# A change to a kernel

A Trainium2 kernel in raw Bass. Each change is traced through the code before it is run; then its result is given, and at the end why.

## The inputs

From the reference program:

~~~python
kernel_name = 'mk_macaron_d1_jaxref_r8_30e8dd'
_drawn_inputs = setup_inputs
def setup_inputs(seed: int=0):
    np.random.seed(seed)
    _w = jnp.asarray
    def _L0_attn_setup():
        import jax, jax.numpy as jnp
        import numpy as np
        B, T, D = (4, 256, 128)
        NUM_HEADS, HEAD_DIM = (16, 64)
        ROPE_THETA = 10000.0
        def precompute_freqs_cis(dim, max_seq_len, theta=10000.0):
            inv_freq = 1.0 / theta ** (jnp.arange(0, dim, 2, dtype=jnp.float32) / dim)
            freqs = jnp.outer(jnp.arange(max_seq_len, dtype=jnp.float32), inv_freq)
            return (jnp.cos(freqs), jnp.sin(freqs))
        def apply_rotary_emb(x, cos, sin):
            c = cos[None, None, :, :]
            s = sin[None, None, :, :]
            x1, x2 = jnp.split(x.astype(jnp.float32), 2, axis=-1)
            return jnp.concatenate([x1 * c - x2 * s, x1 * s + x2 * c], axis=-1).astype(x.dtype)
        key = jax.random.key(seed)
        ks = jax.random.split(key, 5)
        scale = 1.0 / np.sqrt(D)
        return {'x': jax.random.normal(ks[0], (B, T, D), dtype=jnp.float32), 'wq': jax.random.normal(ks[1], (NUM_HEADS * HEAD_DIM, D), dtype=jnp.float32) * scale, 'wk': jax.random.normal(ks[2], (NUM_HEADS * HEAD_DIM, D), dtype=jnp.float32) * scale, 'wv': jax.random.normal(ks[3], (NUM_HEADS * HEAD_DIM, D), dtype=jnp.float32) * scale, 'wo': jax.random.normal(ks[4], (D, NUM_HEADS * HEAD_DIM), dtype=jnp.float32) * scale}
    _L0_attn_in = _L0_attn_setup()
    def _L0_ffn_setup():
        import jax, jax.numpy as jnp
        import numpy as np
        DIM = 128
        HIDDEN = 384
        SCALE = 1.0 / 127.0
        def _dequant(w_int, dtype):
            return w_int.astype(dtype) * jnp.asarray(SCALE, dtype)
        key = jax.random.key(seed)
        k_x, k_g, k_u, k_d = jax.random.split(key, 4)
        x = jax.random.normal(k_x, (4, 256, DIM), dtype=jnp.float32)
        w_gate = jax.random.randint(k_g, (HIDDEN, DIM), -127, 128, dtype=jnp.int32)
        w_up = jax.random.randint(k_u, (HIDDEN, DIM), -127, 128, dtype=jnp.int32)
        w_down = jax.random.randint(k_d, (DIM, HIDDEN), -127, 128, dtype=jnp.int32)
        return {'x': x, 'w_gate': w_gate, 'w_up': w_up, 'w_down': w_down}
    _L0_ffn_in = _L0_ffn_setup()
    _d = {'L0_attn_x': _L0_attn_in['x'], 'L0_attn_wq': _L0_attn_in['wq'], 'L0_attn_wk': _L0_attn_in['wk'], 'L0_attn_wv': _L0_attn_in['wv'], 'L0_attn_wo': _L0_attn_in['wo'], 'L0_ffn_w_gate': _L0_ffn_in['w_gate'], 'L0_ffn_w_up': _L0_ffn_in['w_up'], 'L0_ffn_w_down': _L0_ffn_in['w_down']}
    _x0 = _d['L0_attn_x']
    _d['L0_attn_x'] = jax.random.normal(jax.random.fold_in(jax.random.key(seed), 1), (4, 1024, 128), dtype=_x0.dtype)
    del _x0
    return _d
def setup_inputs(seed=0):
    import zlib
    import numpy as np
    out = dict(_drawn_inputs(seed))
    spreads = {}
    factors = {'L0_attn_wq': 8.0, 'L0_attn_wk': 8.0, 'L0_attn_wv': 8.0, 'L0_attn_wo': 8.0}
    for name, (base, spread) in spreads.items():
        noise = np.random.default_rng([zlib.crc32(name.encode()), seed]).standard_normal(out[name].shape)
        drawn = base * np.exp(spread * noise) if base else spread * noise
        out[name] = jnp.asarray(drawn.astype(out[name].dtype))
    for name, factor in factors.items():
        out[name] = (out[name] * factor).astype(out[name].dtype)
    return out
~~~

## The kernel

This version passes the check below. Parts that the changes do not touch are left out, as marked.

~~~python
import concourse.bass as bass
from concourse import mybir
from contextlib import ExitStack
F32 = mybir.dt.float32
F32R = mybir.dt.float32r
BF16 = mybir.dt.bfloat16
INT32 = mybir.dt.int32
ACT = mybir.ActivationFunctionType
ALU = mybir.AluOpType
AX = mybir.AxisListType
BATCH, SEQ, DIM = 4, 1024, 128
HEADS, HEAD_DIM, HIDDEN = 16, 64, 384
TOKENS = BATCH * SEQ
ROPE_THETA = 10000.0
EPS = 1e-5
DEQUANT = 1.0 / 127.0
SCORE_SCALE = HEAD_DIM ** -0.5
P = 128
CHUNK = 512
N_CHUNKS = TOKENS // CHUNK
FF_TILES = HIDDEN // P
PAIRS = HEADS // 2
ALL_PAIRS = BATCH * PAIRS
BLOCKS = SEQ // P
HALF = HEAD_DIM // 2
MASKED = -1e30
EXP_AND_LN = "natural_log_exp_and_others"
def some(count):
    return not isinstance(count, int) or count > 0
def settle(engine):
    engine.nop(nofuse=True)
def for_each(engine, count, body):
    body(0)
    if count > 1:
        with engine.Fori(1, count) as i:
            body(i)
def macaron_half(nc, tag, x, x_arrived, x_rest_arrived, weights, mean_of, eps_col, mem_a, mem_b, banks, xn_out, x_out, stored, prefetch):
    (gate_high, gate_low), (up_high, up_low), w_down = weights
    with ExitStack() as ctx:
        def sem(name):
            return ctx.enter_context(nc.semaphore(f"{tag}_{name}"))
        def sb(name, shape, dt=F32):
            return ctx.enter_context(nc.sbuf_tensor(f"{tag}_{name}", shape, dt))
        silu, hidden = [mem_a[:, u, :] for u in (0, 1)], [mem_a[:, u, :] for u in (2, 3)]
        xn_b, centred_b = [mem_a[:, u, :] for u in (4, 5)], [mem_a[:, u, :] for u in (6, 7)]
        centred_a, square_a, square_b, xn_a = (mem_b[:, u, :] for u in range(4))
        rstd_a, rstd_b = sb("rstd_a", [P, CHUNK]), sb("rstd_b", [P, CHUNK])
        xn_high = [sb(f"xn_high{u}", [P, CHUNK], F32R) for u in range(2)]
        xn_low = [sb(f"xn_low{u}", [P, CHUNK], F32R) for u in range(2)]
        gate, up, down, mean, var_a, var_b = banks[0:2], banks[2:4], banks[4], banks[5], banks[6], banks[7]
        mean_a_full, centred_a_done, square_a_done = sem("mean_a_full"), sem("centred_a_done"), sem("square_a_done")
        var_a_full, ln_a_done, rstd_a_done, xn_a_done = sem("var_a_full"), sem("ln_a_done"), sem("rstd_a_done"), sem("xn_a_done")
        high_done, low_done = sem("high_done"), sem("low_done")
        mean_b_full, centred_b_done, square_b_done = sem("mean_b_full"), sem("centred_b_done"), sem("square_b_done")
        var_b_full, ln_b_done, rstd_b_done, xn_b_done = sem("var_b_full"), sem("ln_b_done"), sem("rstd_b_done"), sem("xn_b_done")
        gate_full, up_full, silu_done, hidden_done, down_done = (sem(n) for n in (
            "gate_full", "up_full", "silu_done", "hidden_done", "down_done"))
        x_done = sem("x_done")
        norm_b = xn_out is not None
        K = FF_TILES
        PAIRS_OF_CHUNKS = N_CHUNKS // 2
        def cols(c):
            return bass.ds(c * CHUNK, CHUNK)
        def all_chunks(engine, chunk):
            for u in range(2):
                chunk(0, u, True, False)
# ... lines 67 to 71 left out
        with nc.Block() as block:
            @block.tensor
            def _(pe):
                def mean_a(c):
                    if some(c):
                        pe.wait_ge(centred_a_done, c)
                    nc.tensor.matmul(mean[:], mean_of[:], x[:, cols(c)], start=True, stop=True).then_inc(mean_a_full, 1)
                def variance_a(c):
                    pe.wait_ge(square_a_done, c + 1)
                    if some(c):
                        pe.wait_ge(ln_a_done, c)
                    nc.tensor.matmul(var_a[:], mean_of[:], square_a, start=True, stop=True).then_inc(var_a_full, 1)
                def mean_b(c, a_done):
                    pe.wait_ge(x_done, c + 1)
                    pe.wait_ge(centred_a_done, a_done)
                    nc.tensor.matmul(mean[:], mean_of[:], x[:, cols(c)], start=True, stop=True).then_inc(mean_b_full, 1)
                def variance_b(c):
                    pe.wait_ge(square_b_done, c + 1)
                    if some(c):
                        pe.wait_ge(ln_b_done, c)
                    nc.tensor.matmul(var_b[:], mean_of[:], square_b, start=True, stop=True).then_inc(var_b_full, 1)
                def product(out, high, low, u, k):
                    w = slice(k * P, (k + 1) * P)
# ... lines 95 to 97 left out
                def chunk(i, u, first, last):
# ... lines 99 to 117 left out
                    if not last:
                        if first and u == 0 and x_rest_arrived is not None:
                            pe.wait_ge(x_rest_arrived, 16)
                        if norm_b and not first:
                            pe.wait_ge(centred_b_done, c - 1)
# ... lines 123 to 134 left out
                if x_arrived is not None:
                    pe.wait_ge(x_arrived, 16)
                for c in range(2):
                    mean_a(c)
# ... lines 139 to 145 left out
            def _(act):
# ... lines 147 to 163 left out
                def rstd_of_b(c):
# ... lines 165 to 168 left out
                    act.wait_ge(ln_b_done, c + 1)
                    nc.scalar.activation(rstd_b[:], rstd_b[:], ACT.Exp, scale=-0.5).then_inc(rstd_b_done, 1)
                def chunk(i, u, first, last):
                    c = 2 * i + u
# ... lines 173 to 202 left out
            def _(dve):
                def centre_a(c):
                    dve.wait_ge(mean_a_full, c + 1)
                    if some(c):
                        dve.wait_ge(xn_a_done, c)
                    nc.vector.tensor_tensor(centred_a, x[:, cols(c)], mean[:], ALU.subtract).then_inc(centred_a_done, 1)
                def normalise_a(c, u, first):
                    dve.wait_ge(rstd_a_done, c + 1)
                    if some(c):
                        dve.wait_ge(low_done, c)
                    nc.vector.tensor_tensor(xn_a, centred_a, rstd_a[:], ALU.mult).then_inc(xn_a_done, 1)
                    dve.wait_ge(xn_a_done, c + 1)
                    if not first:
                        dve.wait_ge(up_full, K * (c - 1))
                    nc.vector.tensor_copy(xn_high[u][:], xn_a).then_inc(high_done, 1)
                    dve.wait_ge(high_done, c + 1)
                    nc.vector.tensor_tensor(xn_low[u][:], xn_a, xn_high[u][:].bitcast(F32), ALU.subtract).then_inc(low_done, 1)
                def centre_b(c, u):
                    dve.wait_ge(mean_b_full, c + 1)
                    if some(c - 1):
                        dve.wait_ge(xn_b_done, c - 1)
                    nc.vector.tensor_tensor(centred_b[u], x[:, cols(c)], mean[:], ALU.subtract).then_inc(centred_b_done, 1)
                def chunk(i, u, first, last):
                    c = 2 * i + u
                    def hidden_of(k):
                        n, m = K * c + k, K * u + k
                        dve.wait_ge(silu_done, n + 1)
                        dve.wait_ge(up_full, n + 1)
                        if not (first and m < 2):
                            dve.wait_ge(down_done, n - 1)
                        nc.vector.tensor_tensor(hidden[m % 2], silu[m % 2], up[m % 2][:], ALU.mult).then_inc(hidden_done, 1)
                    hidden_of(0)
                    if not last:
                        centre_a(c + 2)
                    hidden_of(1)
                    hidden_of(2)
                    if norm_b and not (first and u == 0):
                        centre_b(c - 1, 1 - u)
                    dve.wait_ge(down_done, K * (c + 1))
                    nc.vector.scalar_tensor_tensor(out=x[:, cols(c)], in0=down[:], scalar=0.5, in1=x[:, cols(c)],
                                                   op0=ALU.mult, op1=ALU.add).then_inc(x_done, 1)
                    if not last:
                        normalise_a(c + 2, u, False)
                if x_arrived is not None:
                    dve.wait_ge(x_arrived, 16)
                for c in range(2):
                    centre_a(c)
                    normalise_a(c, c, True)
                all_chunks(dve, chunk)
                if norm_b:
                    dve.wait_ge(x_done, N_CHUNKS)
                    centre_b(N_CHUNKS - 1, 1)
            if norm_b:
                @block.gpsimd
                def _(pool):
                    def body(i):
                        for u in range(2):
                            c = 2 * i + u
                            if some(i):
                                pool.wait_ge(stored[u], 16 * i)
                            pool.wait_ge(rstd_b_done, c + 1)
                            nc.gpsimd.tensor_tensor(xn_b[u], centred_b[u], rstd_b[:], ALU.mult).then_inc(xn_b_done, 1)
                    for_each(pool, PAIRS_OF_CHUNKS, body)
            @block.sync
            def _(sp):
                def body(i):
                    for u in range(2):
                        c = 2 * i + u
                        if norm_b:
                            sp.wait_ge(xn_b_done, c + 1)
                            sp.dma_start(xn_out[:, cols(c)], xn_b[u]).then_inc(stored[u], 16)
                        else:
                            sp.wait_ge(x_done, c + 1)
                            sp.dma_start(x_out[:, cols(c)], x[:, cols(c)]).then_inc(stored[u], 16)
                body(0)
                if prefetch is not None:
                    xn_cur, w_cur, w_pairs, loaded = prefetch
                    for u in range(2):
                        sp.wait_ge(stored[u], 16)
                    sp.dma_start(xn_cur[:, 0, :], xn_out[:, 0:SEQ]).then_inc(loaded[0], 16)
                    sp.dma_start(w_cur[:, 0, :], w_pairs[0]).then_inc(loaded[0], 16)
                with sp.Fori(1, PAIRS_OF_CHUNKS) as i:
                    body(i)
                if x_out is not None:
                    for u in range(2):
                        sp.wait_ge(stored[u], 16 * PAIRS_OF_CHUNKS)
def attention(nc, x, xn_dram, xn_stored, w_pairs, wo_pairs, xn_cur, w_cur, loaded, cos, sin, tables_arrived, constants,
              probs_mem, v_stage, banks):
    ones64, tri_mask, ident, ident16, mask16 = constants
    ctx = ExitStack()
    with ctx:
        def sb(name, shape, dt=F32):
            return ctx.enter_context(nc.sbuf_tensor(name, shape, dt))
        def sem(name):
            return ctx.enter_context(nc.semaphore(name))
        wo_cur = sb("wo_cur", [P, 2, DIM])
# ... lines 299 to 319 left out
        max_bank, proj_bank, norm_bank = banks[4:6], banks[6], banks[7]
        ahead_banks = banks[0:4]
# ... lines 322 to 327 left out
        proj_full, proj_free = sem("proj_full"), sem("proj_free")
# ... lines 329 to 336 left out
        STEPS = [(0, j) for j in (0, 1, 3, 2)] + [(1, j) for j in (0, 1, 7, 2, 6, 3, 5, 4)]
        LAST = [3, 11]
        NS = len(STEPS)
        DIAG = [s for s, (c, j) in enumerate(STEPS) if j >= 4 * c]
        SUMS = [s for s, (c, j) in enumerate(STEPS) if (c, j) != (1, 0)]
        MAX_TILES = [(h, i, c) for h in range(2) for i in range(BLOCKS) for c in range(i // 4 + 1)]
        NT = len(MAX_TILES) + 1
        PER_STEP = 3
        LAG = 2
        SLOTS = 4
        N_FILL = 16 * 14
        def first_col(s):
            c, j = STEPS[s]
            return max(0, P * (j - 4 * c))
        def proj_unit(p2, u, n):
            return 12 * p2 + 8 * u + n + 1
        def v_unit(quad, n):
            return 12 * quad + 4 + n + 1
        def sums_through(p, s):
            return len(SUMS) * p + len([t for t in SUMS if t <= s])
        def sums_before(p, s, back):
            return sums_through(p, s - back) if s >= back else sums_through(p - 1, s - back + NS)
        PROJ_AT = {1: 0, 3: 1, 5: 2, 7: 3}
        ROPE_AT = {s + 1: n for s, n in PROJ_AT.items()}
        HIGH_AT = {s + 2: n for s, n in PROJ_AT.items()}
        SPLIT_AT = {s + 3: n for s, n in PROJ_AT.items()}
        V_AT = {(0, 9): 0, (0, 10): 1, (0, 11): 2, (1, 0): 3}
        block = ctx.enter_context(nc.Block())
        @block.tensor
        def _(pe):
            def project(p2, u, n, ahead=False):
                t, c = divmod(n, 2)
                if n == 0:
                    pe.wait_ge(loaded[u], 32 * (p2 + 1))
                freed = proj_unit(p2, u, 0 if ahead else n) - 1
                if some(freed):
                    pe.wait_ge(proj_free, freed)
                nc.tensor.matmul((ahead_banks[n] if ahead else proj_bank)[:], w_cur[:, u, t * P:(t + 1) * P], xn_cur[:, u, c * CHUNK:(c + 1) * CHUNK],
                                 start=True, stop=True).then_inc(proj_full, 1)
            def project_v(quad, n):
                if some(v_unit(quad, n) - 1):
                    pe.wait_ge(proj_free, v_unit(quad, n) - 1)
                for b in range(2):
                    last = nc.tensor.matmul(proj_bank[:, 256 * b:256 * (b + 1)],
                                            xn_cur[:, 0, (2 * n + b) * P:(2 * n + b + 1) * P], w_cur[:, 0, 256:512],
                                            start=True, stop=True)
                last.then_inc(proj_full, 1)
            def max_tile(p, u, k):
                h, i, c = MAX_TILES[k]
                w = CHUNK if c < i // 4 else P * (i % 4 + 1)
                if some(NT * p + k - 1 + (k == 0)):
                    pe.wait_ge(max_free, NT * p + k - 1 + (k == 0))
                rows = slice(HEAD_DIM * h, HEAD_DIM * (h + 1))
                nc.tensor.matmul(max_bank[k % 2][:, 0:w], high[u][0][rows, i * P:(i + 1) * P],
                                 high[u][1][rows, c * CHUNK:c * CHUNK + w], start=True, stop=True).then_inc(max_full, 1)
            def max_to_rows(p):
                pe.wait_ge(max_ready, p + 1)
                pe.wait_ge(max_free, NT * p + NT - 2)
                nc.tensor.matmul(max_bank[0][0:2 * BLOCKS, 0:P], max_all[:], ident[:], start=True, stop=True).then_inc(max_full, 1)
            def score(p, u, s, h):
                c, j = STEPS[s]
# ... lines 398 to 426 left out
            def project_out(p, i, u, c):
                if c == 0:
                    pe.wait_ge(wo_loaded[u], 16 * (i + 1))
                pe.wait_ge(head_done, 2 * p + c + 1)
                pe.wait_ge(norm_free, 4 * p + 2 * c + 1)
                nc.tensor.matmul(norm_bank[:], wo_cur[:, u, :], head_out[:, c, :], start=True, stop=True).then_inc(norm_full, 1)
            def pair(i, u, first, last):
                p = 2 * i + u
                has_prev, has_next, has_next2 = not (first and u == 0), not (last and u == 1), not last
                for s in range(NS):
                    if s == 0:
                        if first:
                            pe.wait_ge(ones_done, 4)
                        pe.wait_ge(filled[u], N_FILL * (i + 1))
                        pe.wait_ge(v_copied[u], 16 * (i + 1))
                    if s == 0 and has_next:
                        pe.wait_ge(split_done, 4 * (p + 2))
                    tiles = [k for k in range(PER_STEP * s, PER_STEP * (s + 1)) if has_next and k < NT - 1]
                    for h in range(2):
                        score(p, u, s, h)
                        if tiles:
                            max_tile(p + 1, 1 - u, tiles.pop(0))
                    if s >= LAG:
                        times_v(p, u, s - LAG)
                    elif has_prev:
                        times_v(p - 1, 1 - u, s - LAG + NS)
                    for k in tiles:
                        max_tile(p + 1, 1 - u, k)
                    if s in PROJ_AT and has_next2:
                        project(i + 1, u, PROJ_AT[s])
                    if s == 2 and has_prev:
                        sum_probs(p - 1, 1)
                    if s == 4 and has_prev:
                        project_out(p - 1, i - 1 + u, 1 - u, 1)
                    if s == 6:
                        sum_probs(p, 0)
                    if s == 8:
                        project_out(p, i, u, 0)
                    if (u, s) in V_AT and has_next2:
                        project_v(i + 1, V_AT[u, s])
                    if s == 8 and has_next:
                        max_to_rows(p + 1)
# ... lines 469 to 538 left out
            def pair(i, u, first, last):
                p = 2 * i + u
                has_prev, has_next2 = not (first and u == 0), not last
                for s in range(NS):
                    for h in range(2):
                        exponentials(p, s, h)
                    if s in HIGH_AT and has_next2:
                        round_high(i + 1, u, HIGH_AT[s])
                    if s in PROJ_AT and has_next2:
                        swap(i + 1, u, PROJ_AT[s])
                    if s == 2 and has_prev:
                        invert(p - 1, 1)
                    if s == 6:
                        invert(p, 0)
                    if (u, s) in V_AT and has_next2:
                        keep_v(i + 1, V_AT[u, s], 16 * (i + 1), 16 * (i + 1))
# ... lines 555 to 573 left out
        def _(dve):
# ... lines 575 to 606 left out
            def join_max(p):
                dve.wait_ge(max_free, NT * p + NT - 1)
                both = max_all[:].rearrange("p (h i) -> p h i", h=2)[:, :, 4:]
                left = max_left[:].rearrange("p (h i) -> p h i", h=2)[:, :, 4:]
                nc.vector.tensor_tensor(both, both, left, ALU.max).then_inc(max_ready, 1)
# ... lines 612 to 623 left out
            def add_to_x(p, batch, c):
                dve.wait_ge(norm_full, 4 * p + 2 * c + 2)
                cols = bass.ds(batch * SEQ + c * CHUNK, CHUNK)
                nc.vector.tensor_tensor(x[:, cols], norm_bank[:], x[:, cols], ALU.add).then_inc(norm_free, 1)
            def pair(i, u, first, last):
                p = 2 * i + u
                has_prev, has_next, has_next2 = not (first and u == 0), not (last and u == 1), not last
                for s in range(NS):
                    if has_next:
                        for k in range(PER_STEP * s, min(PER_STEP * (s + 1), NT - 1)):
                            max_of(p + 1, k)
                    if s == 8 and has_next:
                        join_max(p + 1)
                    if s == 9 and has_next:
                        negate_rows(p + 1, i + u, 1 - u)
                    if s == 3 and has_prev:
                        normalise(p - 1, 1)
                    if s == 7:
                        normalise(p, 0)
                    if s in SPLIT_AT and has_next2:
                        split(i + 1, u, SPLIT_AT[s])
                    if s in ROPE_AT and has_next2:
                        rope(i + 1, u, ROPE_AT[s])
                    if s == 5 and has_prev:
                        add_to_x(p - 1, (2 * i + u - 1) // PAIRS, 1)
                    if s == 9:
                        add_to_x(p, i // (PAIRS // 2), 0)
            def rotate_ahead(u):
# ... lines 652 to 655 left out
                split(0, u, 3, ahead=True)
            dve.wait_ge(tables_arrived, 32)
            rotate_ahead(0)
            for k in range(NT - 1):
# ... lines 660 to 672 left out
        @block.gpsimd
        def _(pool):
            def add_terms(p2, u, n, ahead=False):
                m, b = 4 * (2 * p2 + u) + n, ahead and n % 2
                pool.wait_ge(rope_done, m + 1)
                if some(m - ahead):
                    pool.wait_ge(split_done, m - ahead)
                nc.gpsimd.tensor_tensor(rotated_of[b][:], t_cos_of[b][:], t_sin_of[b][:], ALU.add).then_inc(add_done, 1)
            def add_probs(p, s):
                c, j = STEPS[s]
                x0 = first_col(s)
                if (c, j) == (1, 0):
                    return
                pool.wait_ge(probs_done, 2 * NS * p + 2 * s + 2)
                if j == 0 or (c, j) == (1, 1):
                    if some(4 * (p - 1) + 2 * c + 1):
                        pool.wait_ge(norm_full, 4 * (p - 1) + 2 * c + 1)
                else:
                    pool.wait_ge(sum_step, sums_through(p, s) - 1)
                if (c, j) == (0, 0):
                    settle(pool)
                for h in range(2):
                    new = probs[:, s % SLOTS, h, x0:]
                    acc = psum_p[c][h]
                    if (c, j) == (0, 0):
                        last = nc.gpsimd.tensor_copy(acc[:, 0:P], new[:, 0:P])
                    elif j == 1:
                        last = nc.gpsimd.tensor_tensor(acc[:, x0:], probs[:, (s - 1) % SLOTS, h, x0:], new, ALU.add)
                    else:
                        last = nc.gpsimd.tensor_tensor(acc[:, x0:], acc[:, x0:], new, ALU.add)
                last.then_inc(sum_step, 1)
            def pair(i, u, last):
                p = 2 * i + u
                for s in range(NS):
                    if s in ROPE_AT and not last:
                        add_terms(i + 1, u, ROPE_AT[s])
                    add_probs(p, s)
            for u in range(2):
                for h in range(2):
                    nc.gpsimd.memset(k_l1[u][h][HEAD_DIM:HEAD_DIM + 1, :].bitcast(F32), 1.0).then_inc(ones_done, 1)
            pool.wait_ge(ones_done, 4)
            for u in range(2):
                for n in range(4):
                    add_terms(0, u, n, ahead=True)
            for u in range(2):
                pair(0, u, False)
            with pool.Fori(1, ALL_PAIRS // 2 - 1) as i:
                for u in range(2):
                    pair(i, u, False)
            for u in range(2):
                pair(ALL_PAIRS // 2 - 1, u, True)
        @block.sync
        def _(sp):
            def load(p2, u, batch, w_index):
                sp.dma_start(xn_cur[:, u, :], xn_dram[:, bass.ds(batch * SEQ, SEQ)]).then_inc(loaded[u], 16)
                sp.dma_start(w_cur[:, u, :], w_pairs[w_index]).then_inc(loaded[u], 16)
            def load_wo(u, w_index):
                sp.dma_start(wo_cur[:, u, :], wo_pairs[w_index]).then_inc(wo_loaded[u], 16)
            def fill(p, u):
                (qh, kh), (ql, kl) = high[u], low[u]
                sp.wait_ge(split_done, 4 * p + 4)
                settle(sp)
                if some(2 * NS * (p - 1)):
                    sp.wait_ge(scores_full, 2 * NS * (p - 1))
                for h in range(2):
                    rows = slice(HEAD_DIM * h, HEAD_DIM * (h + 1))
                    for dst, src in ((k_hh[u][h][0:HEAD_DIM, :], kh), (k_hh[u][h][HEAD_DIM:P, :], kh),
                                     (q_hl[u][h][0:HEAD_DIM, :], qh), (q_hl[u][h][HEAD_DIM:P, :], ql),
                                     (k_l1[u][h][0:HEAD_DIM, :], kl), (q_hm[u][h][0:HEAD_DIM, :], qh)):
                        sp.dma_start(dst.bitcast(F32), src[rows, :].bitcast(F32)).then_inc(filled[u], 16)
            def copy_v(p, quad, u):
                sp.wait_ge(proj_free, v_unit(quad, 3))
                settle(sp)
                if some(NS * (p - 1)):
                    sp.wait_ge(out_step, NS * (p - 1))
                sp.dma_start(v_cur[:, u, :, :], v_stage[:, :, u * P:(u + 1) * P]).then_inc(v_copied[u], 16)
            def send_max(p, u):
                sp.wait_ge(max_free, NT * (p + 1))
                for h in range(2):
                    sp.dma_start(q_hm[u][h][HEAD_DIM:HEAD_DIM + 1, :].bitcast(F32),
                                 neg_max_rows[BLOCKS * h:BLOCKS * (h + 1), :].bitcast(F32)).then_inc(filled[u], 16)
            def pair(i, u, first, last):
                p = 2 * i + u
                if not (last and u == 1):
                    fill(p + 1, 1 - u)
                    copy_v(p + 1, i + u, 1 - u)
                    if not (last or (last is None and u == 1)):
                        sp.wait_ge(proj_full, proj_unit(i + 1, u, 0) - 1 if not u else v_unit(i + 1, 3))
                        load(i + 1 + u, 1 - u, (2 * i + u + 3) // PAIRS, (2 * i + u + 3) % PAIRS)
                    if not (first and u == 0):
                        sp.wait_ge(norm_full, 4 * (p - 1) + 4)
                    load_wo(1 - u, (2 * i + u + 1) % PAIRS)
                    send_max(p + 1, 1 - u)
            for u in range(2):
                sp.wait_ge(xn_stored[u], 16 * N_CHUNKS // 2)
            load(0, 1, 0, 1)
            load_wo(0, 0)
            fill(0, 0)
            copy_v(0, 0, 0)
            sp.wait_ge(proj_full, v_unit(0, 3))
            load(1, 0, 0, 2)
            send_max(0, 0)
            for u in range(2):
                pair(0, u, True, False)
            with sp.Fori(1, ALL_PAIRS // 2 - 2) as i:
                for u in range(2):
                    pair(i, u, False, False)
            for u in range(2):
                pair(ALL_PAIRS // 2 - 2, u, False, None)
            for u in range(2):
                pair(ALL_PAIRS // 2 - 1, u, False, True)
def macaron(nc, x_t, w_gate_t, w_up_t, w_down_t, w_pairs, wo_pairs, cos_d, sin_d, y_t):
    xn_dram = nc.dram_tensor("xn_scratch", [P, TOKENS], F32, kind="Internal").ap()
    ctx = ExitStack()
    with ctx:
        def sb(name, shape, dt=F32):
            return ctx.enter_context(nc.sbuf_tensor(name, shape, dt))
        x = sb("x", [P, TOKENS])
        shared_a = sb("shared_a", [P, TOKENS])
        shared_b = sb("shared_b", [P, BLOCKS * 256])
        cos, sin = sb("cos", [P, SEQ]), sb("sin", [P, SEQ])
        split_weights = [[sb(f"w_{n}_{part}", [P, HIDDEN], F32R) for part in ("high", "low")] for n in ("gate", "up")]
        w_down = sb("w_down", [P, FF_TILES, DIM])
        mean_of, eps_col = sb("mean_of", [P, P]), sb("eps_col", [P, 1])
        ones64, tri_mask, ident = sb("ones64", [P, HEAD_DIM]), sb("tri_mask", [P, CHUNK]), sb("ident", [P, P])
        ident16, mask16 = sb("ident16", [P, P], BF16), sb("mask16", [P, P], BF16)
        xn_cur = sb("xn_cur", [P, 2, SEQ])
        w_cur = sb("w_cur", [P, 2, 512])
        banks = [ctx.enter_context(nc.psum_tensor(f"bank{i}", [P, CHUNK], F32)) for i in range(8)]
        def sem(name):
            return ctx.enter_context(nc.semaphore(name))
        x_arrived, x_rest_arrived, tables_arrived = sem("x_arrived"), sem("x_rest_arrived"), sem("tables_arrived")
        loaded = [sem(f"loaded{u}") for u in range(2)]
        xn_stored, x_stored = ([sem(f"{n}_stored{u}") for u in range(2)] for n in ("xn", "x"))
        with ExitStack() as setup:
            w_int = [setup.enter_context(nc.sbuf_tensor(f"w_int{n}", [P, HIDDEN], INT32)) for n in range(3)]
            w_float = [setup.enter_context(nc.sbuf_tensor(f"w_float{n}", [P, HIDDEN], F32)) for n in range(2)]
            arrived = [setup.enter_context(nc.semaphore(f"w_arrived{n}")) for n in range(3)]
            constants = setup.enter_context(nc.semaphore("constants"))
            dequantised, high_done, low_done = (setup.enter_context(nc.semaphore(n)) for n in (
                "dequantised", "w_high_done", "w_low_done"))
            with nc.Block() as block:
                @block.sync
                def _(sp):
                    for n, w in enumerate((w_gate_t, w_up_t, w_down_t)):
                        sp.dma_start(w_int[n][:], w).then_inc(arrived[n], 16)
                        if n == 0:
                            sp.dma_start(x[:, 0:2 * CHUNK], x_t[:, 0:2 * CHUNK]).then_inc(x_arrived, 16)
                    sp.dma_start(x[:, 2 * CHUNK:], x_t[:, 2 * CHUNK:]).then_inc(x_rest_arrived, 16)
                    sp.dma_start(cos[:], cos_d).then_inc(tables_arrived, 16)
                    sp.dma_start(sin[:], sin_d).then_inc(tables_arrived, 16)
                @block.vector
                def _(dve):
                    nc.vector.memset(mean_of[:], 1.0 / DIM).then_inc(constants, 1)
                    nc.vector.memset(eps_col[:], EPS).then_inc(constants, 1)
                    nc.vector.memset(ones64[:], 1.0).then_inc(constants, 1)
                    nc.vector.memset(tri_mask[:], 0.0).then_inc(constants, 1)
                    nc.vector.memset(ident[:], 1.0).then_inc(constants, 1)
                    nc.vector.memset(ident16[:], 1.0).then_inc(constants, 1)
                    nc.vector.memset(mask16[:], 0.0).then_inc(constants, 1)
                    for n in range(2):
                        dve.wait_ge(arrived[n], 16)
                        nc.vector.tensor_scalar(w_float[n][:], w_int[n][:], DEQUANT, None, ALU.mult).then_inc(dequantised, 1)
                        dve.wait_ge(dequantised, n + 1)
                        high, low = split_weights[n]
                        nc.vector.tensor_copy(high[:], w_float[n][:]).then_inc(high_done, 1)
                        dve.wait_ge(high_done, n + 1)
                        nc.vector.tensor_tensor(low[:], w_float[n][:], high[:].bitcast(F32), ALU.subtract).then_inc(low_done, 1)
                    dve.wait_ge(arrived[2], 16)
                    nc.vector.tensor_scalar(w_down[:].rearrange("p k d -> p (k d)"), w_int[2][:], DEQUANT, None,
                                            ALU.mult).then_inc(dequantised, 1)
                    dve.wait_ge(low_done, 2)
                    dve.wait_ge(dequantised, 3)
                @block.gpsimd
                def _(pool):
                    pool.wait_ge(constants, 7)
                    for diagonal in (ident, ident16):
                        nc.gpsimd.affine_select(out=diagonal[:], in_=diagonal[:], compare_op=ALU.is_equal, fill=0.0, base=0,
                                                pattern=[[1, P]], channel_multiplier=-1).then_inc(constants, 1)
                    nc.gpsimd.affine_select(out=mask16[:], in_=mask16[:], compare_op=ALU.is_ge, fill=MASKED, base=0,
                                            pattern=[[1, P]], channel_multiplier=-1).then_inc(constants, 1)
                    tri = tri_mask[:, CHUNK - P:]
                    nc.gpsimd.affine_select(out=tri, in_=tri, compare_op=ALU.is_ge, fill=MASKED, base=0,
                                            pattern=[[-1, P]], channel_multiplier=1).then_inc(constants, 1)
                    pool.wait_ge(constants, 11)
        weights = (*split_weights, w_down)
        mem_a = shared_a[:].rearrange("p (t n) -> p t n", n=CHUNK)
        mem_b = shared_b[:].rearrange("p (t n) -> p t n", n=CHUNK)
        v_stage = shared_b[:].rearrange("p (b d) -> p b d", d=256)
        macaron_half(nc, "first", x, x_arrived, x_rest_arrived, weights, mean_of, eps_col, mem_a, mem_b, banks, xn_dram, None,
                     xn_stored, (xn_cur, w_cur, w_pairs, loaded))
        attention(nc, x, xn_dram, xn_stored, w_pairs, wo_pairs, xn_cur, w_cur, loaded, cos, sin, tables_arrived,
                  (ones64, tri_mask, ident, ident16, mask16), shared_a, v_stage, banks)
        macaron_half(nc, "second", x, None, None, weights, mean_of, eps_col, mem_a, mem_b, banks, None, y_t,
                     x_stored, None)
def kernel(L0_attn_x, L0_attn_wq, L0_attn_wk, L0_attn_wv, L0_attn_wo, L0_ffn_w_gate, L0_ffn_w_up, L0_ffn_w_down):
    import numpy as np
    import concourse.bacc as bacc
    from concourse.bass_utils import run_bass_kernel_spmd
    def per_pair(w, heads):
        return np.asarray(w).reshape(-1, heads * HEAD_DIM, DIM).transpose(0, 2, 1)
    wq, wk = per_pair(L0_attn_wq, 2), per_pair(L0_attn_wk, 2)
    wv = np.repeat(per_pair(L0_attn_wv, 4), 2, axis=0)
# ... lines 876 to 878 left out
    c, s = np.cos(angles).astype(np.float32), np.sin(angles).astype(np.float32)
    arrays = {
        "x_t": np.ascontiguousarray(np.asarray(L0_attn_x).reshape(TOKENS, DIM).T),
        "w_gate_t": np.ascontiguousarray(np.asarray(L0_ffn_w_gate).T),
        "w_up_t": np.ascontiguousarray(np.asarray(L0_ffn_w_up).T),
        "w_down_t": np.ascontiguousarray(w_down),
        "w_pairs": np.ascontiguousarray(np.concatenate([wq, wk, wv], axis=2)),
        "wo_pairs": np.ascontiguousarray(np.asarray(L0_attn_wo).T.reshape(PAIRS, P, DIM)),
        "cos_d": np.ascontiguousarray(np.concatenate([c, c, c, c])),
        "sin_d": np.ascontiguousarray(np.concatenate([-s, s, -s, s])),
    }
    nc = bacc.Bacc("TRN2", target_bir_lowering=False, num_devices=1)
    args = [nc.dram_tensor(n, a.shape, mybir.dt.from_np(a.dtype), kind="ExternalInput").ap() for n, a in arrays.items()]
    y_t = nc.dram_tensor("y_t", [P, TOKENS], F32, kind="ExternalOutput").ap()
# ... lines 893 to 896 left out
~~~

## The check

Each version is built for the chip and then run in the instruction-level simulator with its race detector on. The run must end, and the outputs must be finite and agree with the reference within bounds. A version can fail by a data race, a semaphore race, a deadlock, NaN or inf, wrong values, a read of memory that it has not written, or a refusal by the build. The simulator fills memory that was never written with NaN and refuses most reads of bytes that still belong to an earlier tile. The race detector takes semaphore waits and drains, with what follows from them, as order. Queue order serves between TensorE's matmuls and transposes, except in the row-tile case below; on another engine it does not order a compute instruction's write after an earlier compute instruction's read, whatever the distance. It also counts as data races, when nothing orders them, two engines on one PSUM bank and 32-partition quadrant, reads included; two matmuls from different row tiles of one tiling mode into one bank and quadrant; and two Pool instructions in which different Q7 cores both read or both write the same 16 partitions, the cores being counted from each operand's start partition. A wait on an engine's compute instruction covers its earlier compute instructions. Most reads of SBUF or PSUM bytes last written under another tensor's name are refused, padding included.

## Change 1, to the kernel above

~~~diff
--- before.py
+++ after.py
@@ -1,5 +1,6 @@
 import concourse.bass as bass
 from concourse import mybir
+from collections import namedtuple
 from contextlib import ExitStack
 F32 = mybir.dt.float32
 F32R = mybir.dt.float32r
@@ -25,6 +26,7 @@
 HALF = HEAD_DIM // 2
 MASKED = -1e30
 EXP_AND_LN = "natural_log_exp_and_others"
+Ahead = namedtuple("Ahead", "w_plain w_arrived w_out w_qk w_v xn_cur qk_loaded v_loaded xn_loaded")
 def some(count):
     return not isinstance(count, int) or count > 0
 def settle(engine):
@@ -34,7 +36,7 @@
     if count > 1:
         with engine.Fori(1, count) as i:
             body(i)
-def macaron_half(nc, tag, x, x_arrived, x_rest_arrived, weights, mean_of, eps_col, mem_a, mem_b, banks, xn_out, x_out, stored, prefetch):
+def macaron_half(nc, tag, x, x_arrived, x_rest_arrived, weights, mean_of, eps_col, mem_a, mem_b, banks, xn_out, x_out, stored, ahead):
     (gate_high, gate_low), (up_high, up_low), w_down = weights
     with ExitStack() as ctx:
         def sem(name):
@@ -42,7 +44,7 @@
         def sb(name, shape, dt=F32):
             return ctx.enter_context(nc.sbuf_tensor(f"{tag}_{name}", shape, dt))
         silu, hidden = [mem_a[:, u, :] for u in (0, 1)], [mem_a[:, u, :] for u in (2, 3)]
-        xn_b, centred_b = [mem_a[:, u, :] for u in (4, 5)], [mem_a[:, u, :] for u in (6, 7)]
+        xn_b_parts = [mem_a[:, u:u + 2, :].bitcast(F32R) for u in (4, 6)]
         centred_a, square_a, square_b, xn_a = (mem_b[:, u, :] for u in range(4))
         rstd_a, rstd_b = sb("rstd_a", [P, CHUNK]), sb("rstd_b", [P, CHUNK])
         xn_high = [sb(f"xn_high{u}", [P, CHUNK], F32R) for u in range(2)]
@@ -57,6 +59,11 @@
             "gate_full", "up_full", "silu_done", "hidden_done", "down_done"))
         x_done = sem("x_done")
         norm_b = xn_out is not None
+        if norm_b:
+            xn_b, centred_b = ([sb(f"{n}{u}", [P, CHUNK])[:] for u in range(2)] for n in ("xn_b", "centred_b"))
+            w_parts = sb("w_parts", [P, PAIRS, 2, 512], F32R)
+            w_high_done, w_low_done, w_stored = sem("w_high_done"), sem("w_low_done"), sem("w_stored")
+            xn_b_high_done, xn_b_low_done = sem("xn_b_high_done"), sem("xn_b_low_done")
         K = FF_TILES
         PAIRS_OF_CHUNKS = N_CHUNKS // 2
         def cols(c):
@@ -258,10 +265,23 @@
                     def body(i):
                         for u in range(2):
                             c = 2 * i + u
+                            pool.wait_ge(rstd_b_done, c + 1)
+                            nc.gpsimd.tensor_tensor(xn_b[u], centred_b[u], rstd_b[:], ALU.mult).then_inc(xn_b_done, 1)
+                            pool.wait_ge(xn_b_done, c + 1)
                             if some(i):
                                 pool.wait_ge(stored[u], 16 * i)
-                            pool.wait_ge(rstd_b_done, c + 1)
-                            nc.gpsimd.tensor_tensor(xn_b[u], centred_b[u], rstd_b[:], ALU.mult).then_inc(xn_b_done, 1)
+                            settle(pool)
+                            nc.gpsimd.tensor_copy(xn_b_parts[u][:, 0, :], xn_b[u]).then_inc(xn_b_high_done, 1)
+                            pool.wait_ge(xn_b_high_done, c + 1)
+                            nc.gpsimd.tensor_tensor(xn_b_parts[u][:, 1, :], xn_b[u], xn_b_parts[u][:, 0, :].bitcast(F32),
+                                                    ALU.subtract).then_inc(xn_b_low_done, 1)
+                    for n in range(PAIRS // 2):
+                        pairs = slice(2 * n, 2 * n + 2)
+                        pool.wait_ge(ahead.w_arrived, 16 * (n + 1))
+                        nc.gpsimd.tensor_copy(w_parts[:, pairs, 0, :], ahead.w_plain[:, pairs, :]).then_inc(w_high_done, 1)
+                        pool.wait_ge(w_high_done, n + 1)
+                        nc.gpsimd.tensor_tensor(w_parts[:, pairs, 1, :], ahead.w_plain[:, pairs, :],
+                                                w_parts[:, pairs, 0, :].bitcast(F32), ALU.subtract).then_inc(w_low_done, 1)
                     for_each(pool, PAIRS_OF_CHUNKS, body)
             @block.sync
             def _(sp):
@@ -269,26 +289,34 @@
                     for u in range(2):
                         c = 2 * i + u
                         if norm_b:
-                            sp.wait_ge(xn_b_done, c + 1)
-                            sp.dma_start(xn_out[:, cols(c)], xn_b[u]).then_inc(stored[u], 16)
+                            sp.wait_ge(xn_b_low_done, c + 1)
+                            sp.dma_start(xn_out[:, :, cols(c)], xn_b_parts[u][:].bitcast(F32)).then_inc(stored[u], 16)
                         else:
                             sp.wait_ge(x_done, c + 1)
                             sp.dma_start(x_out[:, cols(c)], x[:, cols(c)]).then_inc(stored[u], 16)
+                if norm_b:
+                    for n in range(PAIRS // 2):
+                        sp.wait_ge(w_low_done, n + 1)
+                        for pair in (2 * n, 2 * n + 1):
+                            sp.dma_start(ahead.w_out[pair], w_parts[:, pair, :, :].bitcast(F32)).then_inc(w_stored, 16)
                 body(0)
-                if prefetch is not None:
-                    xn_cur, w_cur, w_pairs, loaded = prefetch
+                if norm_b:
+                    sp.wait_ge(w_stored, 16 * PAIRS)
                     for u in range(2):
                         sp.wait_ge(stored[u], 16)
-                    sp.dma_start(xn_cur[:, 0, :], xn_out[:, 0:SEQ]).then_inc(loaded[0], 16)
-                    sp.dma_start(w_cur[:, 0, :], w_pairs[0]).then_inc(loaded[0], 16)
+                    sp.dma_start(ahead.w_qk[:].bitcast(F32), ahead.w_out[0][:, :, 0:256]).then_inc(ahead.qk_loaded, 16)
+                    sp.dma_start(ahead.w_v[:].bitcast(F32), ahead.w_out[0][:, :, 256:512]).then_inc(ahead.v_loaded, 16)
+                    sp.dma_start(ahead.xn_cur[:].bitcast(F32), xn_out[:, :, 0:SEQ]).then_inc(ahead.xn_loaded, 16)
                 with sp.Fori(1, PAIRS_OF_CHUNKS) as i:
                     body(i)
                 if x_out is not None:
                     for u in range(2):
                         sp.wait_ge(stored[u], 16 * PAIRS_OF_CHUNKS)
-def attention(nc, x, xn_dram, xn_stored, w_pairs, wo_pairs, xn_cur, w_cur, loaded, cos, sin, tables_arrived, constants,
+def attention(nc, x, xn_dram, xn_stored, wo_pairs, ahead_of, cos, sin, tables_arrived, constants,
               probs_mem, v_stage, banks):
     ones64, tri_mask, ident, ident16, mask16 = constants
+    w_split, w_qk, w_v, xn_cur = ahead_of.w_out, ahead_of.w_qk, ahead_of.w_v, ahead_of.xn_cur
+    qk_loaded, v_loaded, xn_loaded = ahead_of.qk_loaded, ahead_of.v_loaded, ahead_of.xn_loaded
     ctx = ExitStack()
     with ctx:
         def sb(name, shape, dt=F32):
@@ -367,19 +395,27 @@
             def project(p2, u, n, ahead=False):
                 t, c = divmod(n, 2)
                 if n == 0:
-                    pe.wait_ge(loaded[u], 32 * (p2 + 1))
+                    pe.wait_ge(qk_loaded, 16 * (2 * p2 + u + 1))
+                    if u == 0:
+                        pe.wait_ge(xn_loaded, 16 * (p2 + 1))
                 freed = proj_unit(p2, u, 0 if ahead else n) - 1
                 if some(freed):
                     pe.wait_ge(proj_free, freed)
-                nc.tensor.matmul((ahead_banks[n] if ahead else proj_bank)[:], w_cur[:, u, t * P:(t + 1) * P], xn_cur[:, u, c * CHUNK:(c + 1) * CHUNK],
-                                 start=True, stop=True).then_inc(proj_full, 1)
+                out = (ahead_banks[n] if ahead else proj_bank)[:]
+                w, xs = slice(t * P, (t + 1) * P), slice(c * CHUNK, (c + 1) * CHUNK)
+                nc.tensor.matmul(out, w_qk[:, 0, w], xn_cur[:, 0, xs], start=True, stop=False)
+                nc.tensor.matmul(out, w_qk[:, 0, w], xn_cur[:, 1, xs], start=False, stop=False)
+                nc.tensor.matmul(out, w_qk[:, 1, w], xn_cur[:, 0, xs], start=False, stop=True).then_inc(proj_full, 1)
             def project_v(quad, n):
+                if n == 0:
+                    pe.wait_ge(v_loaded, 16 * (quad + 1))
                 if some(v_unit(quad, n) - 1):
                     pe.wait_ge(proj_free, v_unit(quad, n) - 1)
                 for b in range(2):
-                    last = nc.tensor.matmul(proj_bank[:, 256 * b:256 * (b + 1)],
-                                            xn_cur[:, 0, (2 * n + b) * P:(2 * n + b + 1) * P], w_cur[:, 0, 256:512],
-                                            start=True, stop=True)
+                    out, keys = proj_bank[:, 256 * b:256 * (b + 1)], slice((2 * n + b) * P, (2 * n + b + 1) * P)
+                    nc.tensor.matmul(out, xn_cur[:, 0, keys], w_v[:, 0, :], start=True, stop=False)
+                    nc.tensor.matmul(out, xn_cur[:, 0, keys], w_v[:, 1, :], start=False, stop=False)
+                    last = nc.tensor.matmul(out, xn_cur[:, 1, keys], w_v[:, 0, :], start=False, stop=True)
                 last.then_inc(proj_full, 1)
             def max_tile(p, u, k):
                 h, i, c = MAX_TILES[k]
@@ -723,9 +759,11 @@
                 pair(ALL_PAIRS // 2 - 1, u, True)
         @block.sync
         def _(sp):
-            def load(p2, u, batch, w_index):
-                sp.dma_start(xn_cur[:, u, :], xn_dram[:, bass.ds(batch * SEQ, SEQ)]).then_inc(loaded[u], 16)
-                sp.dma_start(w_cur[:, u, :], w_pairs[w_index]).then_inc(loaded[u], 16)
+            def load_qk(w_index):
+                sp.dma_start(w_qk[:].bitcast(F32), w_split[w_index][:, :, 0:256]).then_inc(qk_loaded, 16)
+            def load_v_and_xn(w_index, batch):
+                sp.dma_start(w_v[:].bitcast(F32), w_split[w_index][:, :, 256:512]).then_inc(v_loaded, 16)
+                sp.dma_start(xn_cur[:].bitcast(F32), xn_dram[:, :, bass.ds(batch * SEQ, SEQ)]).then_inc(xn_loaded, 16)
             def load_wo(u, w_index):
                 sp.dma_start(wo_cur[:, u, :], wo_pairs[w_index]).then_inc(wo_loaded[u], 16)
             def fill(p, u):
@@ -756,22 +794,26 @@
                 if not (last and u == 1):
                     fill(p + 1, 1 - u)
                     copy_v(p + 1, i + u, 1 - u)
-                    if not (last or (last is None and u == 1)):
-                        sp.wait_ge(proj_full, proj_unit(i + 1, u, 0) - 1 if not u else v_unit(i + 1, 3))
-                        load(i + 1 + u, 1 - u, (2 * i + u + 3) // PAIRS, (2 * i + u + 3) % PAIRS)
                     if not (first and u == 0):
                         sp.wait_ge(norm_full, 4 * (p - 1) + 4)
                     load_wo(1 - u, (2 * i + u + 1) % PAIRS)
+                    if not (last or (last is None and u == 1)):
+                        sp.wait_ge(proj_full, proj_unit(i + 1, u, 3))
+                        load_qk((2 * i + u + 3) % PAIRS)
                     send_max(p + 1, 1 - u)
-            for u in range(2):
-                sp.wait_ge(xn_stored[u], 16 * N_CHUNKS // 2)
-            load(0, 1, 0, 1)
+                    if u == 1 and not (last or last is None):
+                        load_v_and_xn((2 * i + 4) % PAIRS, (2 * i + 4) // PAIRS)
             load_wo(0, 0)
+            sp.wait_ge(proj_full, proj_unit(0, 0, 3))
+            load_qk(1)
             fill(0, 0)
             copy_v(0, 0, 0)
-            sp.wait_ge(proj_full, v_unit(0, 3))
-            load(1, 0, 0, 2)
             send_max(0, 0)
+            for u in range(2):
+                sp.wait_ge(xn_stored[u], 16 * N_CHUNKS // 2)
+            sp.wait_ge(proj_full, proj_unit(0, 1, 3))
+            load_qk(2)
+            load_v_and_xn(2, 0)
             for u in range(2):
                 pair(0, u, True, False)
             with sp.Fori(1, ALL_PAIRS // 2 - 2) as i:
@@ -781,8 +823,9 @@
                 pair(ALL_PAIRS // 2 - 2, u, False, None)
             for u in range(2):
                 pair(ALL_PAIRS // 2 - 1, u, False, True)
-def macaron(nc, x_t, w_gate_t, w_up_t, w_down_t, w_pairs, wo_pairs, cos_d, sin_d, y_t):
-    xn_dram = nc.dram_tensor("xn_scratch", [P, TOKENS], F32, kind="Internal").ap()
+def macaron(nc, x_t, w_gate_t, w_up_t, w_down_t, w_qkv, wo_pairs, cos_d, sin_d, y_t):
+    xn_dram = nc.dram_tensor("xn_scratch", [P, 2, TOKENS], F32, kind="Internal").ap()
+    w_split = nc.dram_tensor("w_scratch", [PAIRS, P, 2, 512], F32, kind="Internal").ap()
     ctx = ExitStack()
     with ctx:
         def sb(name, shape, dt=F32):
@@ -796,13 +839,17 @@
         mean_of, eps_col = sb("mean_of", [P, P]), sb("eps_col", [P, 1])
         ones64, tri_mask, ident = sb("ones64", [P, HEAD_DIM]), sb("tri_mask", [P, CHUNK]), sb("ident", [P, P])
         ident16, mask16 = sb("ident16", [P, P], BF16), sb("mask16", [P, P], BF16)
-        xn_cur = sb("xn_cur", [P, 2, SEQ])
-        w_cur = sb("w_cur", [P, 2, 512])
+        xn_cur = sb("xn_cur", [P, 2, SEQ], F32R)
+        w_qk = sb("w_qk", [P, 2, 256], F32R)
+        w_v = sb("w_v", [P, 2, 256], F32R)
         banks = [ctx.enter_context(nc.psum_tensor(f"bank{i}", [P, CHUNK], F32)) for i in range(8)]
         def sem(name):
             return ctx.enter_context(nc.semaphore(name))
         x_arrived, x_rest_arrived, tables_arrived = sem("x_arrived"), sem("x_rest_arrived"), sem("tables_arrived")
-        loaded = [sem(f"loaded{u}") for u in range(2)]
+        w_arrived, qk_loaded, v_loaded, xn_loaded = (sem(n) for n in ("w_arrived", "qk_loaded", "v_loaded", "xn_loaded"))
+        first_half = ctx.enter_context(ExitStack())
+        w_plain = first_half.enter_context(nc.sbuf_tensor("w_plain", [P, PAIRS, 512], F32))
+        ahead = Ahead(w_plain, w_arrived, w_split, w_qk, w_v, xn_cur, qk_loaded, v_loaded, xn_loaded)
         xn_stored, x_stored = ([sem(f"{n}_stored{u}") for u in range(2)] for n in ("xn", "x"))
         with ExitStack() as setup:
             w_int = [setup.enter_context(nc.sbuf_tensor(f"w_int{n}", [P, HIDDEN], INT32)) for n in range(3)]
@@ -819,6 +866,9 @@
                         if n == 0:
                             sp.dma_start(x[:, 0:2 * CHUNK], x_t[:, 0:2 * CHUNK]).then_inc(x_arrived, 16)
                     sp.dma_start(x[:, 2 * CHUNK:], x_t[:, 2 * CHUNK:]).then_inc(x_rest_arrived, 16)
+                    for n in range(PAIRS // 2):
+                        pairs = slice(2 * n, 2 * n + 2)
+                        sp.dma_start(w_plain[:, pairs, :], w_qkv[:, pairs, :]).then_inc(w_arrived, 16)
                     sp.dma_start(cos[:], cos_d).then_inc(tables_arrived, 16)
                     sp.dma_start(sin[:], sin_d).then_inc(tables_arrived, 16)
                 @block.vector
@@ -860,8 +910,9 @@
         mem_b = shared_b[:].rearrange("p (t n) -> p t n", n=CHUNK)
         v_stage = shared_b[:].rearrange("p (b d) -> p b d", d=256)
         macaron_half(nc, "first", x, x_arrived, x_rest_arrived, weights, mean_of, eps_col, mem_a, mem_b, banks, xn_dram, None,
-                     xn_stored, (xn_cur, w_cur, w_pairs, loaded))
-        attention(nc, x, xn_dram, xn_stored, w_pairs, wo_pairs, xn_cur, w_cur, loaded, cos, sin, tables_arrived,
+                     xn_stored, ahead)
+        first_half.close()
+        attention(nc, x, xn_dram, xn_stored, wo_pairs, ahead, cos, sin, tables_arrived,
                   (ones64, tri_mask, ident, ident16, mask16), shared_a, v_stage, banks)
         macaron_half(nc, "second", x, None, None, weights, mean_of, eps_col, mem_a, mem_b, banks, None, y_t,
                      x_stored, None)
@@ -882,7 +933,7 @@
         "w_gate_t": np.ascontiguousarray(np.asarray(L0_ffn_w_gate).T),
         "w_up_t": np.ascontiguousarray(np.asarray(L0_ffn_w_up).T),
         "w_down_t": np.ascontiguousarray(w_down),
-        "w_pairs": np.ascontiguousarray(np.concatenate([wq, wk, wv], axis=2)),
+        "w_qkv": np.ascontiguousarray(np.concatenate([wq, wk, wv], axis=2).transpose(1, 0, 2)),
         "wo_pairs": np.ascontiguousarray(np.asarray(L0_attn_wo).T.reshape(PAIRS, P, DIM)),
         "cos_d": np.ascontiguousarray(np.concatenate([c, c, c, c])),
         "sin_d": np.ascontiguousarray(np.concatenate([-s, s, -s, s])),
~~~

### Trace

1. Diff inventory.
- `Ahead`: a namedtuple that replaces the `prefetch` tuple.
- First half: `xn_b_parts` views tiles 4:6 and 6:8 of `mem_a` as F32R. `xn_b`, `centred_b`, `w_parts` and five semaphores are new.
- Pool: splits weights in four steps behind `w_arrived`, then splits each normalised chunk.
- SP, first half: stores `w_parts` with `w_stored`, stores the chunk parts, then prefetches into `w_qk`, `w_v`, `xn_cur`.
- PE: `project` and `project_v` become three F32R products. They wait on `qk_loaded`, `xn_loaded`, `v_loaded`.
- SP, attention: loads split in two and moved, and the `xn_stored` wait moves after `send_max(0, 0)`.
- `macaron`: new DRAM scratch, single-buffered operands, `w_plain` in `first_half`, and four DMAs on `w_arrived` in the setup block.
- Host: `w_pairs` becomes `w_qkv`, transposed to [128, 8, 512].

2. Host and shapes. `w_qkv[:, pairs, :]` is [128, 2, 512], the same as `w_plain[:, pairs, :]`. `w_out[pair]` is [128, 2, 512], the same as `w_parts[:, pair, :, :]`. `xn_out[:, :, cols(c)]` is [128, 2, 512] and matches `xn_b_parts[u]`. The prefetch slices [:, :, 0:256] and [256:512] fill `w_qk` and `w_v` exactly. Shapes agree.

3. Space. `w_plain` takes 16 KiB and `w_parts` 32 KiB. The first half's printed tensors come to about 140 KiB, far below 208 KiB. The attention operands stay at 8 + 2 + 2 = 12 KiB, as before. `first_half` closes after `setup`, in stack order.

4. Pool chunk body. Can `xn_b[u]` be overwritten under the low-part read of chunk c? For c+2 the Pool has first passed `pool.wait_ge(xn_b_done, c + 2)`, met by a later Pool instruction, so chunk c's subtract is covered. High is written after `stored[u]` reaches 16*i, which covers the previous DMA read of those tiles. The low part reads high after `xn_b_high_done`. SP waits on `xn_b_low_done`. These are ordered. DVE's `centre_b` still waits on `xn_b_done`, which follows the read of `centred_b`.

5. Can Pool and SP block each other at the start? Pool runs its four weight steps before any chunk and needs only `w_arrived`. SP needs `w_low_done` 1 to 4 before `body(0)`. Neither waits on the other backwards. `w_stored` is waited on only at 16*8 = 128, the full sum of eight stores, so that wait identifies all of them.

6. Next, the weight arrival. The setup block issues, for n = 0..3, `sp.dma_start(w_plain[:, pairs, :], w_qkv[:, pairs, :]).then_inc(w_arrived, 16)`, with no wait between. Pool then does `pool.wait_ge(ahead.w_arrived, 16 * (n + 1))`, that is 16, 32, 48, 64.
   - Each transfer covers 128 partitions and so runs on 16 engines, each posting +1.
   - At the threshold 16, fifteen increments of transfer 0 plus one of transfer 1 are enough. The remaining engine of transfer 0 may still be writing `w_plain[:, 0:2, :]` when `tensor_copy` reads it.
   - The Trainium skill's DMA page (Why a DMA increments its semaphore by 16) says exactly this of two DMAs in flight on one semaphore: the wait can pass before the earlier one has landed. Being on one issuing queue does not make the first 16 increments those of transfer 0.

7. Is there another line that closes it? Between the DMAs and Pool lies the end of the setup block. The kernel does not treat a block's end as DMA completion: `x_arrived`, `x_rest_arrived` and `tables_arrived` are filled in that same block and each waited on later. `tables_arrived` is waited on at its full 32. `arrived[n]` is one semaphore per weight, since those are consumed one at a time. Pool's other printed waits in the setup block are on `constants`, which does not cover DMAs. In the first half, no Pool wait comes ahead of `w_arrived`. Only the last threshold, 64, is the full sum; 16, 32 and 48 are ambiguous. Nothing closes it.

8. Attention loads of Q/K weights. Load index 0 is the prefetch, 1 follows `proj_unit(0,0,3)` = 4, and 2 follows `proj_unit(0,1,3)` = 12. Pair p then issues index p+3 after the projection of index p+2, whose own wait needed `16 * (p + 3)`. So only one load is in flight on `qk_loaded`. For i = 1, u = 0: SP waits `proj_unit(2,0,3)` = 28, then loads index 5. The projection at i = 1, u = 1 waits 16*6 = 96, six loads. The last load is index 31 at i = 14, u = 0. This count closes.

9. V and xn. Quad 0 comes from the prefetch, quad 1 from `load_v_and_xn(2, 0)`, and pair (i,1) loads quad i+2 after `proj_unit(i+1,1,3)` = 12*(i+1)+12. All V units of quad i+1 end at 12*(i+1)+8, and `project(i+1, 1, 3)` is the last reader of `xn_cur`. The write follows all readers. i = 13 loads quad 15, and the None trip skips.

10. The delayed `xn_stored` wait: can `probs` in `shared_a` be written while the last chunk stores still read tiles 4..7? With `probs[:, s % SLOTS, h, ...]`, steps 0 and 1 use tiles 0..3 and step 2 reaches tiles 4 and 5. Before PE issues step 2 scores, `project(1, 0, 0)` at s = 1 waits `xn_loaded` for 32. That load is issued after both `xn_stored` waits. The printed order closes this for `probs`; other temporaries lie in left-out lines.

11. PE accumulation. Each output group is start, middle, stop, and the two 256-column groups in `project_v` are sequential: the second `start` clears bits of a group already finished. F32R operands are written by DMA through the F32 view from rounded parts, as `fill` does. The dropped low-by-low product is tiny.

12. Weighing. Attention's counts hold. The fault is in the first half and comes first: `w_arrived` thresholds 16, 32 and 48 can be met by increments from different DMAs. The unordered `w_plain` read is the consequence, but the ambiguous wait is the primary form, so a semaphore race is the forecast. The remaining doubt is whether the detector accepts same-queue DMAs as ordered.

Verdict before the run: it fails with a semaphore race (chance of passing: 14 in 100).

### Result

The version failed with a semaphore race.

~~~text
SemaphoreRace: Pool (I-874) waits for semaphore $103 w_arrived >= 16, which can be met by SP (I-57) (incremented it to 16) and also by SP (I-60) (incremented it to 64): on hardware the wait may pass after either.
~~~

## Trying a fix

Step 6 found it: SP I-57 takes `w_arrived` to 16 and I-60 to 64 with no wait between, so Pool I-874's wait for 16 names no transfer. The repair must wait for 64, the full sum; this needs no new semaphore. `w_stored` and `tables_arrived` already wait for their sums.

~~~diff
--- before.py
+++ after.py
@@ -278,5 +278,5 @@
                     for n in range(PAIRS // 2):
                         pairs = slice(2 * n, 2 * n + 2)
-                        pool.wait_ge(ahead.w_arrived, 16 * (n + 1))
+                        pool.wait_ge(ahead.w_arrived, 16 * (PAIRS // 2))
                         nc.gpsimd.tensor_copy(w_parts[:, pairs, 0, :], ahead.w_plain[:, pairs, :]).then_inc(w_high_done, 1)
                         pool.wait_ge(w_high_done, n + 1)
~~~

Four transfers add 64 in all, so `16 * (PAIRS // 2)` is met only when all have landed; no later increment exists. The DMAs wait on nothing in Pool, so no deadlock arises, and space and semaphore counts stay. The remaining risk is a fault the first one hid, most likely in attention, where the `xn_stored` wait now comes late and left-out lines may reuse `shared_a` earlier. The printed counts otherwise close, which weighs towards a pass. Chance of passing: 77 in 100.

The patched version passed the check.

The pass confirms that the race on `w_arrived` is gone and that the check finds no second fault; the patched version was not run on a chip. The patch cures the fault. It gives up the overlap of the first split steps with the later transfers, and its repeated waits inside the loop are redundant after the first. The try says that the repair "must wait for 64", which is too strict: one semaphore per transfer, as `arrived[n]` has, would also serve.

## Why change 1 failed

The deciding rule comes from the Trainium skill's DMA page: each of these 128-partition DMAs gets its 16 as +1 from 16 engines that finish independently, and completion is not FIFO per issuing engine, so with all four issued and no wait between them only their sum, 64, is unambiguous. Before the change the projection weights had no staged wait: PE waited `loaded[u]` at `32 * (p2 + 1)`, the full sum of the DMAs issued. By the same page a chip could read stale weights; not run.

The trace in hindsight. The forecast was right. Step 6 decided it, and step 7 confirmed that no other Pool wait covers the transfers and that the weights of the setup block use one `arrived[n]` each.

The counts of steps 8 and 9 hold when recounted: `proj_unit(2, 0, 3)` = 28, last Q/K index 31 at i = 14, last V quad 15 at i = 13.

The message settles the doubt in step 12: SP's queue order does not order DMA increments for the checker. Step 10 left temporaries in left-out lines open. The patched version's pass shows that the simulator found no fault there.

To carry over. When a change splits one load into several DMAs on one semaphore, check each wait's threshold against every increment that may have been made by then. An increment that the wait does not count is safe when it is ordered after the wait, or after the increments that the wait counts. So a staged wait needs one semaphore per transfer, or a next transfer that is issued only after that wait or after the earlier transfers have completed; otherwise wait for the sum of all that were issued.
